# A change to a kernel

A Trainium2 kernel in raw Bass. Each change is traced through the code before it is run; then its result is given, and at the end why.

## The kernel

This version passes the check below. Parts that the changes do not touch are left out, as marked.

~~~python
from contextlib import ExitStack
import numpy as np
import concourse.bass as bass
from concourse import mybir
F32 = mybir.dt.float32
F32R = mybir.dt.float32r
ALU = mybir.AluOpType
ACT = mybir.ActivationFunctionType
AX_X = mybir.AxisListType.X
P = 128
B, C, H, W = 4, 256, 64, 64
CB = C // P
# ... lines 13 to 17 left out
SPX = SH * SW
HALF = SPX // 2
# ... lines 20 to 22 left out
MID1 = 64
STEPS = 4 * B
# ... lines 25 to 59 left out
DRAIN = STEPS - LAG
# ... lines 61 to 79 left out
def build(nc, x, w1, b1, w2, b2, v1, g1, c1, v2, g2, c2, v3, g3, c3, out):
    bands = nc.dram_tensor("bands", (BANDS,), F32, kind="Internal").ap()
    x1_dram = nc.dram_tensor("x1_dram", (STEPS, CB, P, SPX), F32, kind="Internal").ap()
    y1_dram = nc.dram_tensor("y1_dram", (STEPS, MID1, SPX), F32, kind="Internal").ap()
    top = ExitStack()
    with top:
        def sem(name):
            return top.enter_context(nc.semaphore(name))
        def sb(stack, name, shape, dt=F32):
            return stack.enter_context(nc.sbuf_tensor(name, shape, dt))
# ... lines 90 to 95 left out
        stats1 = sb(top, "stats1", [MID1, 2 * STEPS, 6])
# ... lines 97 to 120 left out
        v1raw = sb(l0a, "v1raw", [MID1, C])
# ... lines 122 to 133 left out
        x1 = sb(l0b, "x1", [P, CB, HALF])
        x1_hi = sb(l0b, "x1_hi", [P, CB, HALF], F32R)
        x1_lo = sb(l0b, "x1_lo", [P, CB, HALF], F32R)
        y1 = sb(l0b, "y1", [MID1, 2, HALF])
        logit = sb(l0b, "logit", [P, 4, BANK])
        me = sb(l0b, "me", [P, BANK])
        mo = sb(l0b, "mo", [P, BANK])
        probs = sb(l0b, "probs", [P, 4, 4, KK])
        raw = sb(l0b, "raw", [P, NT, PXB])
        l0b.close()
        l0r.close()
        l0.close()
        l1 = ExitStack()
        y = sb(l1, "y", [P, 8, SPX])
        v2_hi = sb(l1, "v2_hi", [P, 6, P], F32R)
        v2_lo = sb(l1, "v2_lo", [P, 6, P], F32R)
        v3_hi = sb(l1, "v3_hi", [P, 2, C], F32R)
        v3_lo = sb(l1, "v3_lo", [P, 2, C], F32R)
        v3raw = sb(l1, "v3raw", [P, CB, 2, MID1])
        v2raw = sb(l1, "v2raw", [MID1, 2, MID1 * 9])
        stats = sb(l1, "stats", [P, 16, 6])
        mv = sb(l1, "mv", [P, 16])
        scale = sb(l1, "scale", [P, 4])
        shift = sb(l1, "shift", [P, 4])
        l0d = ExitStack()
        xq2 = sb(l0d, "xq2", [P, 4, CB, 8, W])
        xT2_hi = sb(l0d, "xT2_hi", [P, NT, C], F32R)
        xT2_lo = sb(l0d, "xT2_lo", [P, NT, C], F32R)
        band2_hi = sb(l0d, "band2_hi", [P, NT, WIN, SW], F32R)
        band2_lo = sb(l0d, "band2_lo", [P, NT, WIN, SW], F32R)
# ... lines 164 to 169 stand in the diff
        h2_lo = sb(h2s, "h2_lo", [P, 8, SPX], F32R)
        stats3 = sb(h2s, "stats3", [P, CB, 32, 6])
        h2s.close()
        h1_hi = sb(l1, "h1_hi", [P, B, 2, SH + 1, SW + 2], F32R)
        h1_lo = sb(l1, "h1_lo", [P, B, 2, SH + 1, SW + 2], F32R)
        x1in = sb(l1, "x1in", [P, X1_SLOTS, 4, SPX])
        l1.close()
        outs = [y[:, 4 * k:4 * k + 4, :].rearrange("p i e -> p (i e)").rearrange("p (r c) -> p r c", c=W) for k in range(2)]
        zeroed, consts, masked = sem("zeroed"), sem("consts"), sem("masked")
        small_loaded, bn_loaded, w1_loaded = sem("small_loaded"), sem("bn_loaded"), [sem("w1_loaded0"), sem("w1_loaded1")]
        bands_zero, edge_done = sem("bands_zero"), sem("edge_done")
        prep_pe, prep_dve = sem("prep_pe"), sem("prep_dve")
        weff_done, whi_done, wf_done, wlo_done = sem("weff_done"), sem("whi_done"), sem("wf_done"), sem("wlo_done")
        v1_hi_done, v1_lo_done = sem("v1_hi_done"), sem("v1_lo_done")
        wmade, wsum_hi_done, wsum_lo_done = sem("wmade"), sem("wsum_hi_done"), sem("wsum_lo_done")
        x_loaded = [sem(f"x_loaded{i}") for i in range(XBUFS)]
        pads_done, a_done, b_done, c_done = sem("pads_done"), sem("a_done"), sem("b_done"), sem("c_done")
        sig_dve, sig_pool, sig_step = sem("sig_dve"), sem("sig_pool"), sem("sig_step")
        sig_hi_done, sig_lo_done, chunk_done = sem("sig_hi_done"), sem("sig_lo_done"), sem("chunk_done")
        comb_done, spilled, add_done = sem("comb_done"), sem("spilled"), sem("add_done")
        max_done, sub_done, exp_done = sem("max_done"), sem("sub_done"), sem("exp_done")
        norm_done, probs_done = sem("norm_done"), sem("probs_done")
        scattered, raw_loaded = sem("scattered"), [sem("raw_loaded0"), sem("raw_loaded1")]
        bt_done, band_hi_done, band_lo_done = sem("bt_done"), sem("band_hi_done"), sem("band_lo_done")
        xq_loaded = [sem("xq_loaded0"), sem("xq_loaded1")]
        xq2_loaded = [sem(f"xq2_loaded{i}") for i in range(4)]
        xt_done, xT_hi_done, xT_lo_done = sem("xt_done"), sem("xT_hi_done"), sem("xT_lo_done")
# ... lines 197 to 203 stand in the diff
        relu1, h1_hi_done, h1_lo_done = sem("relu1"), sem("h1_hi_done"), sem("h1_lo_done")
        relu2, h2_hi_done, h2_lo_done, h2_lo_pool = sem("relu2"), sem("h2_hi_done"), sem("h2_lo_done"), sem("h2_lo_pool")
        c2_done, c2_copied, c2_stat = sem("c2_done"), sem("c2_copied"), sem("c2_stat")
        c3_done, c3_stat = sem("c3_done"), sem("c3_stat")
        f_done, f_added, f_out = sem("f_done"), sem("f_added"), sem("f_out")
        x1_back = [sem(f"x1_back{k}") for k in range(X1_SLOTS)]
        out_stored = [sem("out_stored0"), sem("out_stored1")]
        block = top.enter_context(nc.Block())
        def schedule(q):
            conv = q // 2 if q < 2 * PAIRS else None
            first = SLOTS * q
            image = q - LAG if 0 <= q - LAG < STEPS else None
            tail = q - LAG - 1 if 0 <= q - LAG - 1 < STEPS else None
            coming = q - LAG + 1 if 0 <= q - LAG + 1 < STEPS else None
            soft = q // 2 - 1 if q % 2 == 0 and 0 <= q // 2 - 1 < PAIRS else None
            return conv, first, image, tail, coming, soft
        def positions(flat, off, step):
            return bass.AP(tensor=flat.tensor, offset=flat.offset + off,
                           ap=[list(flat.ap[0]), [step, 4 * JN], [4 * JN * step, 8], [1, 2]])
        def packed(flat):
            return flat.rearrange("p (m g b) -> p m g b", g=8, b=2)
        def every_fourth(flat, t):
            return flat[:, 2 * t:2 * t + 8 * SH * JN - 6].rearrange("p (m b) -> p m b", b=2)[:, ::4, :]
        def xflat(i):
            return xbuf[:, i % XBUFS, :]
        def made(eng, k):
            eng.wait_ge(sig_pool if chunk_of(k)[1] in BY_POOL else sig_dve, signals(k))
# ... lines 231 to 245 left out
        def wait_slot(eng, g, t):
# ... lines 247 to 251 left out
            elif t >= 4:
                eng.wait_ge(unit_done, len(UNITS) * g + last_unit(t - 4) + 1)
            elif g:
                eng.wait_ge(unit_done, len(UNITS) * (g - 1) + last_unit(t + 4) + 1)
        def band_at(g, t):
            if g >= DRAIN:
                return band2_hi[:, t, :, :], band2_lo[:, t, :, :]
            return band_hi[:, t % 4, :, :], band_lo[:, t % 4, :, :]
        def xT_pair(g, pt):
            if g >= DRAIN:
                return xT2_hi[:, 2 * pt:2 * pt + 2, :], xT2_lo[:, 2 * pt:2 * pt + 2, :]
            at = (NT * g + 2 * pt) % XT_SLOTS
            return xT_hi[:, at:at + 2, :], xT_lo[:, at:at + 2, :]
        def wait_xT(eng, g, pt):
            if g >= DRAIN:
                if g > DRAIN:
                    eng.wait_ge(unit_done, len(UNITS) * (g - 1) + last_unit(2 * pt + 1) + 1)
                else:
                    eng.wait_ge(chunk_done, NCHUNK)
                return
            before = NT * g + 2 * pt + 1 - XT_SLOTS
            if before >= 0:
                eng.wait_ge(unit_done, len(UNITS) * (before // NT) + last_unit(before % NT) + 1)
        def late(g, h):
            return 2 * g + h >= 2 * DRAIN - 1
        def second(g, h):
            return g >= DRAIN and h == 1
        def psX(g, h):
# ... lines 280 to 285 stand in the diff
            return None if second(g, h) else 2 * g + h
        turns = []
        def take(kind, g, i):
            late = [t for t in turns if t[4]]
            now = (kind, g, i) == ("proj", DRAIN - 1, 1) or g >= DRAIN
            turns.append((kind, g, i, (2, 5, 6, 7)[len(late) % 4] if now else 5 + len(turns) % 3, now))
        for q in range(2 * PAIRS):
            conv, first, image, tail, coming, soft = schedule(q)
            for kind, of, i in (("band", image, 0), ("x", image, 0), ("band", image, 1), ("band", image, 2),
                                ("proj", tail, 1), ("x", image, 1), ("band", image, 3), ("band", image, 4),
                                ("x", image, 2), ("band", image, 5), ("band", image, 6), ("x", image, 3),
                                ("band", image, 7), ("proj", image, 0)):
                if of is not None:
                    take(kind, of, i)
        for g in range(DRAIN, STEPS):
            if g == DRAIN + 1:
                take("proj", g - 1, 1)
            for t in range(NT):
                if t % 2 == 0:
                    take("x", g, t // 2)
                if t == 2 and g != DRAIN + 1:
                    take("proj", g - 1, 1)
                take("band", g, t)
            take("proj", g, 0)
        take("proj", STEPS - 1, 1)
        turn_of = {t[0:3]: n for n, t in enumerate(turns)}
        def turn_bank(kind, g, i):
            return ps[:, turns[turn_of[kind, g, i]][3], :]
        def take_bank(eng, kind, g, i):
            n = turn_of[kind, g, i]
            held = [t for t in turns[0:n] if t[3] == turns[n][3]]
            if held:
# ... lines 318 to 320 left out
                elif before == "x":
                    eng.wait_ge(xT_lo_done, 4 * gb + ib + 1)
                else:
                    eng.wait_ge(y1_done, 2 * gb + ib + 1)
# ... lines 325 to 327 left out
            return turn_bank(kind, g, i)
# ... lines 329 to 338 left out
        def v2_of(rows, ty):
            at = (ty % 2) * 3 * MID1
            return psR[ty // 2][rows, at:at + 3 * MID1].rearrange("p (t m) -> p t m", m=MID1)
        def v2_blocks(v):
            even, odd = slice(0, MID1), slice(MID1, P)
# ... lines 344 to 346 left out
        def _(sp):
# ... lines 348 to 383 left out
            def load_xq(g, pt):
                if g == DRAIN + 1:
                    sp.wait_ge(chunk_done, NCHUNK)
                elif g > DRAIN + 1:
                    sp.wait_ge(xt_done, 4 * (g - 1) + pt + 1)
                elif pt >= 2:
                    sp.wait_ge(xt_done, 4 * g + pt - 1)
                elif g:
# ... lines 392 to 401 left out
            def spill(s, first):
                sp.wait_ge(comb_done, comb(s, C_ZERO - 1 if first == 1 else C_INF))
                if s:
                    sp.wait_ge(add_done, 2 * s)
                cols = slice(1, 3) if first == 1 else slice(0, 4, 3)
                sp.dma_start(up[0:P - 2, cols, :], logit[2:P, cols, 0:3 * KP]).then_inc(spilled, 16)
                sp.dma_start(dn[2:P, cols, :], logit[0:P - 2, cols, BANK - 3 * KP:BANK]).then_inc(spilled, 16)
            def scatter(s):
                sp.wait_ge(probs_done, s + 1)
                for h in range(2):
                    if s:
                        sp.wait_ge(raw_loaded[h], 16 * 2 * s)
                n = (K - 1) * SW + K
                for row in range(4):
                    dst = bass.AP(tensor=bands.tensor, offset=32 * row * PXSTRIDE + (row + 1) * SW - PAD,
                                  ap=[[TSTRIDE, P], [8 * PXSTRIDE + 1, 4], [1, n]])
                    sp.dma_start(dst, wide[:, :, row, 0:n]).then_inc(scattered, 16)
            def load_raw(g, h):
                sp.wait_ge(scattered, 64 * (g // 2 + 1))
                if g:
                    sp.wait_ge(bt_done, NT * (g - 1) + (5 if h == 0 else NT))
                else:
                    sp.wait_ge(chunk_done, 1)
                src = bass.AP(tensor=bands.tensor, offset=(8 * h + g % 2) * TSTRIDE,
                              ap=[[PXSTRIDE, P], [2 * TSTRIDE, 4], [1, PXB]])
                sp.dma_start(raw[:, 4 * h:4 * h + 4, :], src).then_inc(raw_loaded[h], 16)
            def store_y(g):
# ... lines 429 to 440 stand in the diff
                if soft is not None:
                    spill(soft, 0)
                if image is not None:
                    load_xq(image, 2)
                if q % 2 == 1 and conv is not None:
                    load_x(2 * conv + XBUFS)
                if tail is not None:
                    store_y(tail)
                if image is not None:
                    load_xq(image, 3)
                if soft is not None:
                    scatter(soft)
                if q % 2 == 1 and conv is not None:
                    load_x(2 * conv + 1 + XBUFS)
                    spill(conv, 1)
                if coming is not None:
                    load_xq(coming, 0)
                    load_raw(coming, 0)
                if coming is not None:
                    load_xq(coming, 1)
                    load_raw(coming, 1)
            def load_v():
                sp.wait_ge(chunk_done, NCHUNK)
                sp.wait_ge(comb_done, COMBOS * PAIRS)
                for g in range(2):
                    sp.dma_start(v3raw[:, :, g, :], v3.rearrange("(b p) m x y -> p b (m x y)", p=P)).then_inc(v_loaded, 16)
                    sp.dma_start(v2raw[:, g, :], v2.rearrange("o i y x -> o (i y x)")).then_inc(v_loaded, 16)
            for q in range(2 * PAIRS):
                half(q)
            spill(PAIRS - 1, 0)
            load_v()
            for pt in (2, 3):
                load_xq(DRAIN, pt)
            for pt in range(4):
                load_xq(DRAIN + 1, pt)
            store_y(DRAIN - 1)
            scatter(PAIRS - 1)
            for h in range(2):
                load_raw(DRAIN + 1, h)
            store_y(DRAIN)
            for h in range(2):
                for pt in (2 * h, 2 * h + 1):
                    load_xq(DRAIN + 2, pt)
                load_raw(DRAIN + 2, h)
            for i in range(4):
                load_y(i)
            store_y(DRAIN + 1)
            for i in range(4, STEPS - LAG):
                load_y(i)
            store_y(DRAIN + 2)
            for h in range(2):
                sp.wait_ge(x1_stored[h], 16 * STEPS)
            def load_x1(u):
                n, cb = u // 2, u % 2
# ... lines 495 to 501 stand in the diff
                store_out(sp, u)
                if u + X1_SLOTS < 8:
                    load_x1(u + X1_SLOTS)
            for k in range(2):
                sp.wait_ge(out_stored[k], 16 * 8)
        @block.gpsimd
        def _(pool):
            for t in (ident[:, :], gavg[:, :], up[:, :, :], dn[:, :, :], smx[:, :, :]):
                pool.memset(t, 0.0).then_inc(consts, 1)
            for t in (ones[:, :], inside[:, :, :]):
                pool.memset(t, 1.0).then_inc(consts, 1)
            pool.memset(bias[:, :], 0.0).then_inc(consts, 1)
            for c0, c1 in ((0, 2 * PAD), (2 * PAD + W, XC)):
                pool.memset(xbuf[:, :, 0:SH * XC].rearrange("p i (r c) -> p i r c", c=XC)[:, :, :, c0:c1], 0.0).then_inc(consts, 1)
            pool.memset(xbuf[:, :, SH * XC:XLEN], 0.0).then_inc(consts, 1)
            pool.wait_ge(consts, 11)
            puts = [(ident[:, :], 1.0, 0), (gavg[:, :], 0.5, 0), (gavg[:, :], 0.5, 64), (gavg[:, :], 0.5, -64)]
            for i, (t, value, off) in enumerate(puts):
                if i:
                    pool.wait_ge(masked, i)
                pool.affine_select(out=t, in_=t, compare_op=ALU.not_equal, fill=value, base=off, pattern=[[-1, P]],
                                   channel_multiplier=1).then_inc(masked, 1)
            pool.wait_ge(masked, len(puts))
            pool.memset(wide[:, :, :, :], 0.0).then_inc(zeroed, 1)
            def signal(k):
                s, point, cb = chunk_of(k)
                if point not in BY_POOL:
# ... lines 529 to 533 left out
                pool.tensor_tensor(whole[:, k % TBUFS, :].rearrange("p (m b) -> p m b", b=2), two[:, :, 1, :], two[:, :, 0, :],
                                   ALU.add if point == ONE else ALU.subtract).then_inc(sig_pool, 1)
# ... lines 536 to 562 left out
                if 0 < k < NCHUNK - RING + 2:
                    sig_lo(k + RING - 2)
                if 0 < k < NCHUNK - RING + 1:
                    signal(k + RING - 1)
                for i in range(2 * PAIRS):
                    if i and k == chunk_at(i // 2, TWO, i % 2) - RING + 4:
                        c_of(i)
                    if k == chunk_at(i // 2, INF, i % 2) - RING + 2:
                        pads(i)
            signal(1)
            sig_lo(0)
            signal(2)
            sig_lo(1)
            sig_lo(2)
            for i in range(5):
                filter_lo(i)
            c_of(0)
            for i in range(5, CB * len(WHOLES)):
                if i == 15:
                    sig_lo(3)
                    signal(4)
                filter_lo(i)
            for k in range(NCHUNK):
                slot(k)
            pool.wait_ge(chunk_done, NCHUNK)
            pool.wait_ge(sig_lo_done, NCHUNK)
            for t in (v2_hi, v2_lo, v3_hi, v3_lo):
                pool.memset(t[:, :, :].bitcast(F32), 0.0).then_inc(corners, 1)
            pool.wait_ge(unit_done, len(UNITS) * STEPS)
            pool.wait_ge(y_done, 2 * STEPS)
            pool.wait_ge(x1_stored[1], 16 * STEPS)
            for i, (a, e) in enumerate(((1, 0), (0, SH))):
                if i:
                    pool.wait_ge(borders, 2)
                for t in (h1_hi, h1_lo):
                    pool.memset(t[64 * a:64 * a + 64, :, :, e, 1:SW + 1].bitcast(F32), 0.0).then_inc(borders, 1)
            pool.wait_ge(borders, 4)
            for t in (h1_hi, h1_lo):
                for e in (0, SW + 1):
                    pool.memset(t[:, :, :, :, e:e + 1].bitcast(F32), 0.0).then_inc(borders, 1)
            for i in range(H2_DVE, 8):
                pool.wait_ge(h2_hi_done, i + 1)
                pool.tensor_tensor(h2_lo[:, i, :], y[:, i, :], h2_hi[:, i, :].bitcast(F32), ALU.subtract
                                   ).then_inc(h2_lo_pool, 1)
        @block.scalar
        def _(act):
            def copy(dst, src):
                return act.activation(dst, src, ACT.Copy)
            act.wait_ge(prep_pe, 3)
            for kb in range(CB):
                copy(v1pack[:, kb, 0:MID1], psXT[:, kb * MID1:(kb + 1) * MID1]).then_inc(v1_hi_done, 1)
            act.wait_ge(consts, 11)
            def sig_hi(k):
                made(act, k)
                if k >= RING:
                    act.wait_ge(chunk_done, k - RING + 1)
                copy(split(k, 0), positions(whole[:, k % TBUFS, :], 0, 2)).then_inc(sig_hi_done, 1)
            def whole_hi(i):
                cb, j = divmod(i, len(WHOLES))
                act.wait_ge(wmade, MADE[6] * cb + WHOLE_AT[j])
                copy(w_hi[:, cb, WHOLES[j], :], wsum[:, i % 3, :]).then_inc(wsum_hi_done, 1)
            for i in range(CB * K):
                cb, v = divmod(i, K)
                act.wait_ge(weff_done, i + 1)
                if v in DIRECT:
                    copy(w_hi[:, cb, DIRECT[v], :], psW[i % 4][:, 0:NF]).then_inc(whi_done, 1)
                if cb:
                    act.wait_ge(wmade, MADE[3] if v <= 3 else MADE[6])
                copy(wf[:, v, :], psW[i % 4][:, 0:NF]).then_inc(wf_done, 1)
# ... lines 632 to 643 left out
            def x_hi(g, h):
                act.wait_ge(unit_done, len(UNITS) * g + (5 if h == 0 else 10))
                if before_half(g, h):
                    act.wait_ge(y_done, before_half(g, h))
                for cb in range(CB):
                    copy(x1_of(g, h)[1][:, cb, :], psX(g, h)[cb]).then_inc(x1_hi_done, 1)
            def x_out(g, h):
                if g > DRAIN:
                    act.wait_ge(x1_stored[h], 16 * g)
                elif h == 1 and g < DRAIN:
                    act.wait_ge(x1_stored[0], 16 * (g + 1))
                elif h == 0 and g:
                    act.wait_ge(x1_stored[1], 16 * g)
                for cb in range(CB):
                    if late(g, h):
                        act.wait_ge(x1_lo_done, 4 * g + 2 * h + cb + 1)
                    copy(x1_of(g, h)[0][:, cb, :], psX(g, h)[cb]).then_inc(x1_done, 1)
                act.wait_ge(x1_done, 4 * g + 2 * h + 2)
                act.dma_start(x1_dram[g][:, :, h * HALF:(h + 1) * HALF].rearrange("b p e -> p b e"),
                              x1_of(g, h)[0][:, :, :]).then_inc(x1_stored[h], 16)
            def xT(g, pt):
                act.wait_ge(xt_done, 4 * g + pt + 1)
                wait_xT(act, g, pt)
                copy(xT_pair(g, pt)[0], turn_bank("x", g, pt).rearrange("p (t c) -> p t c", c=C)).then_inc(xT_hi_done, 1)
            def bandhi(g, t):
                act.wait_ge(bt_done, NT * g + t + 1)
                wait_slot(act, g, t)
                lo, hi = band_cols(t)
# ... lines 672 to 680 stand in the diff
                act.activation(probs[:, :, :, 1:KK], probs[:, :, :, 1:KK], ACT.Exp).then_inc(exp_done, 1)
            def half(q):
                conv, first, image, tail, coming, soft = schedule(q)
                for part in range(2 * SLOTS):
                    if part == 0 and tail is not None:
                        x_hi(tail, 1)
                        x_out(tail, 1)
                    if image is not None:
                        if part in (0, 2, 4):
                            bandhi(image, part // 2)
                        if part in (1, 5, 8):
                            xT(image, part // 3)
                        if part == 6:
                            bandhi(image, 3)
                        if part == 7:
                            bandhi(image, 4)
                        if part == 9:
                            bandhi(image, 5)
                        if part == 10:
                            bandhi(image, 6)
                        if part == 11:
                            x_hi(image, 0)
                            x_out(image, 0)
                    if part == 6 and tail is not None:
                        yhalf(tail, 1)
                    if part == 6 and soft is not None:
                        exponentials(soft)
                    if part == 12 and image is not None:
# ... lines 709 to 729 left out
                    if t == 7:
                        x_hi(g, 0)
                    bandhi(g, t)
                x_out(g, 0)
                yhalf(g, 0)
            def prepare():
                act.wait_ge(corners, 4)
                act.wait_ge(vt_done, 2)
                for a in range(2):
                    rows = slice(64 * a, 64 * a + 64)
                    for dst, ty in v2_blocks(v2_hi)[3 * a:3 * a + 3]:
                        copy(dst, v2_of(rows, ty)).then_inc(v_hi_done, 1)
                    copy(v3_hi[rows, a, :], psR[1][rows, C:2 * C]).then_inc(v_hi_done, 1)
            for q in range(2 * PAIRS):
                half(q)
            for g in range(DRAIN, STEPS):
                drain(g)
            x_hi(STEPS - 1, 1)
            yhalf(STEPS - 1, 1)
            x_out(STEPS - 1, 1)
            def root(i, k):
                act.wait_ge(bn_dve, k)
                act.activation(mv[:, 8:10], mv[:, 6:8], ACT.Sqrt).then_inc(bn_act, 1)
            root(1, BN1_ROOT)
            act.wait_ge(bn_dve, BN1_END)
            act.wait_ge(y_loaded, 16 * (STEPS - LAG))
            act.wait_ge(unit_done, len(UNITS) * STEPS)
# ... lines 757 to 763 stand in the diff
                    copy(h1_part(h1_hi, i, a), y_part(i, a)).then_inc(h1_hi_done, 1)
            act.wait_ge(h1_lo_done, 16)
            for k in range(16):
                act.wait_ge(c2_done, k + 1)
                copy(y[:, k // 2, (k % 2) * HALF:(k % 2 + 1) * HALF], ps[:, k % 8, :]).then_inc(c2_copied, 1)
            root(2, BN2_ROOT)
            act.wait_ge(bn_dve, BN2_END)
            for i in range(8):
                if i == 0:
                    act.wait_ge(c2_copied, 16)
                act.activation(y[:, i, :], y[:, i, :], ACT.Relu, bias=shift[:, 1:2], scale=scale[:, 1:2]).then_inc(relu2, 1)
                act.wait_ge(relu2, i + 1)
                copy(h2_hi[:, i, :], y[:, i, :]).then_inc(h2_hi_done, 1)
            root(3, BN3_ROOT)
            act.wait_ge(bn_dve, BN3_END)
            for u in range(8):
                cb = u % 2
                for k in range(8):
                    h, a, b = k // 4, (k // 2) % 2, k % 2
                    act.wait_ge(f_added, 8 * u + k + 1)
                    if u >= 2 and k % 4 == 0:
                        act.wait_ge(out_stored[u % 2], 16 * (2 * (u // 2 - 1) + 2))
                    act.activation(outs[u % 2][:, 32 * h + a:32 * h + 32:2, b::2],
                                   x1in[:, u % X1_SLOTS, 2 * a + b, h * HALF:(h + 1) * HALF].rearrange("p (r c) -> p r c", c=SW),
                                   ACT.Relu, bias=shift[:, 2 + cb:3 + cb]).then_inc(f_out, 1)
        @block.tensor
        def _(pe):
# ... lines 791 to 797 left out
            for kb in range(CB):
                pe.transpose(psXT[:, kb * MID1:(kb + 1) * MID1], v1raw[:, kb * P:(kb + 1) * P],
                             ident[0:MID1, 0:MID1]).then_inc(prep_pe, 1)
# ... lines 801 to 865 left out
            def unit(g, i):
# ... lines 867 to 871 left out
                elif first and g:
# ... lines 873 to 886 left out
            def proj(g, h):
                bank = take_bank(pe, "proj", g, h)
# ... lines 889 to 895 left out
            def half(q):
                conv, first, image, tail, coming, soft = schedule(q)
                for part in range(2 * SLOTS + 1):
# ... lines 899 to 903 left out
                    if part == 5 and tail is not None:
                        proj(tail, 1)
                    if image is not None:
# ... lines 907 to 928 left out
                        if part == 14:
                            unit(image, 6)
                            proj(image, 0)
# ... lines 932 to 935 left out
            def drain(g):
                if g == DRAIN + 1:
                    proj(g - 1, 1)
                    prepare()
                for t in range(NT):
                    if t % 2 == 0:
                        x_T(g, t // 2)
                    if t == 2 and g != DRAIN + 1:
                        proj(g - 1, 1)
# ... lines 945 to 948 left out
                proj(g, 0)
                for i in (7, 8, 9):
                    unit(g, i)
            def prepare():
# ... lines 953 to 955 left out
                for k in range(2):
                    for t in range(6 - 3 * k):
                        mm = pe.transpose(psR[k][:, t * MID1:(t + 1) * MID1], v2raw[:, :, 6 * k + t::9],
                                          ident[0:MID1, 0:MID1])
# ... lines 960 to 965 left out
            for g in range(DRAIN, STEPS):
                drain(g)
            proj(STEPS - 1, 1)
# ... lines 969 to 972 left out
            pe.matmul(ps[:, 7, 0:2], gavg[0:MID1, :], mv[0:MID1, 0:2], start=True, stop=True).then_inc(bn_pe, 1)
# ... lines 974 to 993 left out
            def last(k, cb, a, sub, h):
                return mm3(ps[:, k % 8, :], v3_hi[:, a, cb * P:(cb + 1) * P], v3_lo[:, a, cb * P:(cb + 1) * P],
                           h2_hi[:, sub, h * HALF:(h + 1) * HALF], h2_lo[:, sub, h * HALF:(h + 1) * HALF], True, True)
            for k in range(64):
# ... lines 998 to 1000 left out
                elif k % 8 == 0:
# ... lines 1002 to 1014 left out
        def _(dve):
# ... lines 1016 to 1019 left out
            for i, cols in enumerate((ident[:, 14::16], ident[:, 0::16], ident[:, 0:16], ident[:, P - 16:P],
                                      ident[:, 15::16], ident[:, 1::16])):
                dve.tensor_reduce(edge[:, i:i + 1], cols, AX_X, ALU.add).then_inc(edge_done, 1)
            dve.wait_ge(edge_done, 6)
            dve.tensor_tensor(edge[:, 0:2], edge[:, 0:2], edge[:, 4:6], ALU.add).then_inc(edge_done, 1)
            dve.wait_ge(edge_done, 7)
            dve.tensor_scalar(edge[:, 0:4], edge[:, 0:4], -1.0, 1.0, ALU.mult, ALU.add).then_inc(edge_done, 1)
# ... lines 1027 to 1041 left out
            for kb in range(CB):
                minus(v1pack[:, kb, MID1:P], psXT[:, kb * MID1:(kb + 1) * MID1],
                      v1pack[:, kb, 0:MID1].bitcast(F32)).then_inc(v1_lo_done, 1)
# ... lines 1045 to 1048 left out
            def filter_op(out, factor, a, b):
                if counted[0]:
                    dve.wait_ge(wmade, counted[0])
                dve.scalar_tensor_tensor(out=out, in0=a, scalar=factor, in1=b, op0=ALU.mult, op1=ALU.add).then_inc(wmade, 1)
# ... lines 1053 to 1063 left out
            def signal(k):
# ... lines 1065 to 1072 left out
                def make(factor, a, b, done):
                    dve.scalar_tensor_tensor(out=dst, in0=a, scalar=factor, in1=b, op0=ALU.mult, op1=ALU.add).then_inc(done, 1)
# ... lines 1075 to 1085 left out
            def a_of(i):
# ... lines 1087 to 1090 left out
                dve.scalar_tensor_tensor(out=flat[:, 0:n], in0=flat[:, 0:n], scalar=-2.0, in1=flat[:, 2:n + 2],
                                         op0=ALU.mult, op1=ALU.add).then_inc(a_done, 1)
            def b_of(i):
# ... lines 1094 to 1097 left out
                dve.scalar_tensor_tensor(out=pairs2.rearrange("p (m c) -> p m c", c=4), in0=a, scalar=-0.25, in1=b,
                                         op0=ALU.mult, op1=ALU.add).then_inc(b_done, 1)
# ... lines 1100 to 1121 left out
            def combine(s, i):
# ... lines 1123 to 1134 left out
                elif i < C_HALF:
# ... lines 1136 to 1142 left out
                dve.scalar_tensor_tensor(out=dst, in0=m, scalar=factor, in1=src, op0=ALU.mult, op1=ALU.add).then_inc(comb_done, 1)
            def softmax_top(s):
                dve.wait_ge(spilled, 64 * (s + 1))
                dve.wait_ge(comb_done, COMBOS * (s + 1))
                for i, (t, r0) in enumerate(((up, 4), (dn, 3))):
# ... lines 1148 to 1150 left out
                    dve.scalar_tensor_tensor(out=part, in0=t[:, :, :], scalar=edge[:, i:i + 1], in1=part,
                                             op0=ALU.mult, op1=ALU.add).then_inc(add_done, 1)
# ... lines 1153 to 1161 left out
            def softmax_end(s):
                dve.wait_ge(exp_done, 2 * s + 2)
                m = smx[:, 0:2, :].rearrange("p i (w r) -> p i w r", r=4)
                dve.tensor_reduce(m[:, 0], probs[:, :, :, :], AX_X, ALU.add).then_inc(norm_done, 1)
# ... lines 1166 to 1168 left out
                part = me[:, 0:16 * K].rearrange("p (w r v) -> p w r v", r=4, v=K)
                dve.tensor_tensor(part, m[:, 1].unsqueeze(3).to_broadcast([P, 4, 4, K]),
                                  inside[:, :, :].unsqueeze(2).to_broadcast([P, 4, 4, K]), ALU.mult).then_inc(norm_done, 1)
                dve.wait_ge(norm_done, 3 * s + 3)
                if s:
                    dve.wait_ge(scattered, 64 * s)
                dve.tensor_tensor(wide.rearrange("p w r (u c) -> p (w r) u c", c=SW)[:, :, :, 0:K],
                                  probs.rearrange("p w r (u v) -> p (w r) u v", v=K),
                                  me[:, 0:16 * K].rearrange("p (m v) -> p m v", v=K).unsqueeze(2).to_broadcast([P, 16, K, K]),
                                  ALU.mult).then_inc(probs_done, 1)
            def x_lo(g, h):
                for cb in range(CB):
                    dve.wait_ge(x1_hi_done if late(g, h) else x1_done, 4 * g + 2 * h + cb + 1)
                    if cb == 0 and before_half(g, h):
                        dve.wait_ge(y_done, before_half(g, h))
                    minus(x1_of(g, h)[2][:, cb, :], psX(g, h)[cb], x1_of(g, h)[1][:, cb, :].bitcast(F32)).then_inc(x1_lo_done, 1)
            def xT(g, pt):
                dve.wait_ge(xT_hi_done, 4 * g + pt + 1)
                wait_xT(dve, g, pt)
                hi, lo = xT_pair(g, pt)
                minus(lo, turn_bank("x", g, pt).rearrange("p (t c) -> p t c", c=C), hi.bitcast(F32)).then_inc(xT_lo_done, 1)
            def bandlo(g, t):
                dve.wait_ge(band_hi_done, NT * g + t + 1)
                wait_slot(dve, g, t)
                lo, hi = band_cols(t)
                at = band_at(g, t)
                minus(by_fours(at[1][:, band_rows(t), :]), window_of(turn_bank("band", g, t)[:, lo:hi]),
# ... lines 1196 to 1204 stand in the diff
                          {0: (C_TWO, C_TWO + 1), 2: (C_TWO + 2, C_TWO + 3), 4: (C_HALF, C_HALF + 1, C_HALF + 2), 6: (C_HALF + 3,),
                           8: (C_MHALF, C_MHALF + 1), 10: (C_MHALF + 2, C_MHALF + 3), 12: (C_ZERO,)})
                for part in range(2 * SLOTS):
                    if part == 0 and soft is not None:
                        combine(soft, C_INF)
                    if part in (0, 7) and tail is not None:
                        y_out(tail, part // 7)
                    if image is not None:
                        if part in (1, 3, 5):
                            bandlo(image, part // 2)
                        if part in (2, 6, 9):
                            xT(image, (2, 6, 9).index(part))
                        if part in (7, 8):
                            bandlo(image, part - 4)
                        if part in (10, 11):
                            bandlo(image, part - 5)
                    if part == 2 and tail is not None:
                        x_lo(tail, 1)
                    if part == 12 and image is not None:
                        x_lo(image, 0)
                        xT(image, 3)
                    if conv is not None:
                        for i in combos.get(part, ()):
                            combine(conv, i)
                    if part == 4 and soft is not None:
                        softmax_top(soft)
                    if part == 7 and soft is not None:
# ... lines 1232 to 1274 left out
            for g in range(DRAIN, STEPS):
                drain(g)
            y_out(STEPS - 1, 0)
            x_lo(STEPS - 1, 1)
            y_out(STEPS - 1, 1)
            done = [0]
            def link(op):
                done[0] += 1
                op.then_inc(bn_dve, 1)
                dve.wait_ge(bn_dve, done[0])
            def affine(i, width, var, mean, gamma, beta, roots):
                link(dve.tensor_scalar(mv[:, 6:8], var, EPS, None, ALU.add))
                dve.wait_ge(bn_act, roots)
                sc, sh = scale[:, i:i + width], shift[:, i:i + width]
                link(dve.reciprocal(mv[:, 10:12], mv[:, 8:10]))
                link(dve.tensor_tensor(sc, mv[:, 10:10 + width], gamma, ALU.mult))
                link(dve.tensor_tensor(mv[:, 12:12 + width], mean, sc, ALU.mult))
                link(dve.tensor_tensor(sh, beta, mv[:, 12:12 + width], ALU.subtract))
            def norm(i, pes):
                link(dve.bn_aggr(mv[:, 0:2], stats[:, :, :].rearrange("p k e -> p (k e)")))
                dve.wait_ge(bn_pe, pes)
                link(dve.tensor_copy(mv[:, 2:3], ps[:, 7, 0:1]))
                link(dve.tensor_tensor(mv[:, 3:4], mv[:, 0:1], mv[:, 2:3], ALU.subtract))
                link(dve.scalar_tensor_tensor(out=mv[:, 4:5], in0=mv[:, 3:4], scalar=mv[:, 3:4], in1=mv[:, 1:2],
                                              op0=ALU.mult, op1=ALU.add))
                dve.wait_ge(bn_pe, pes + 1)
                link(dve.tensor_copy(mv[:, 5:6], ps[:, 7, 0:1]))
                affine(i, 1, mv[:, 5:6].to_broadcast([P, 2]), mv[:, 2:3], bn[:, 2 * i:2 * i + 1],
                       bn[:, 2 * i + 1:2 * i + 2], i + 1)
            dve.wait_ge(bn_loaded, 16 * 12)
            dve.wait_ge(y1_stat, 2 * STEPS)
            dve.wait_ge(x1_stored[0], 16 * STEPS)
            dve.wait_ge(x1_stored[1], 16 * STEPS)
            link(dve.bn_aggr(mv[0:MID1, 0:2], stats1[:, :, :].rearrange("p k e -> p (k e)")))
            dve.wait_ge(bn_pe, 1)
            link(dve.tensor_scalar(mv[:, 2:4], ps[:, 7, 0:2], 2.0, None, ALU.mult))
            affine(0, 1, mv[:, 3:4].to_broadcast([P, 2]), mv[:, 2:3], bn[:, 0:1], bn[:, 1:2], 1)
            for i in range(8):
                for a in range(2):
                    dve.wait_ge(h1_hi_done, 2 * i + a + 1)
                    minus(h1_part(h1_lo, i, a), y_part(i, a), h1_part(h1_hi, i, a).bitcast(F32)).then_inc(h1_lo_done, 1)
            for k in range(16):
                dve.wait_ge(c2_copied, k + 1)
                dve.bn_stats(stats[:, k, :], y[:, k // 2, (k % 2) * HALF:(k % 2 + 1) * HALF]).then_inc(c2_stat, 1)
            dve.wait_ge(c2_stat, 16)
            norm(1, 2)
            for i in range(H2_DVE):
                dve.wait_ge(h2_hi_done, i + 1)
                minus(h2_lo[:, i, :], y[:, i, :], h2_hi[:, i, :].bitcast(F32)).then_inc(h2_lo_done, 1)
            for k in range(64):
                dve.wait_ge(c3_done, k + 1)
                dve.bn_stats(stats3[:, k % 2, k // 2, :], ps[:, k % 8, :]).then_inc(c3_stat, 1)
            dve.wait_ge(c3_stat, 64)
            for cb in range(CB):
                link(dve.bn_aggr(mv[:, 2 * cb:2 * cb + 2], stats3[:, cb, :, :].rearrange("p k e -> p (k e)")))
            affine(2, 2, mv[:, 1:4:2], mv[:, 0:4:2], bn[:, 4:6], bn[:, 6:8], 3)
            for k in range(64):
                u, h, sub = k // 8, (k // 4) % 2, k % 4
                cb = u % 2
                if k % 8 == 0:
                    dve.wait_ge(x1_back[u % X1_SLOTS], 16 * (u // X1_SLOTS + 1))
                dve.wait_ge(f_done, k + 1)
                part = x1in[:, u % X1_SLOTS, sub, h * HALF:(h + 1) * HALF]
                dve.scalar_tensor_tensor(out=part, in0=ps[:, k % 8, :], scalar=scale[:, 2 + cb:3 + cb], in1=part,
                                         op0=ALU.mult, op1=ALU.add).then_inc(f_added, 1)
BN1_STAT, BN1_ROOT, BN1_END = 1, 3, 7
BN2_MEAN, BN2_VAR, BN2_ROOT, BN2_END = 8, 11, 13, 17
BN3_ROOT, BN3_END = 20, 24
# ... lines 1343 to 1357 left out
~~~

## The check

Each version is built for the chip and then run in the instruction-level simulator with its race detector on. The run must end, and the outputs must be finite and agree with the reference within bounds. A version can fail by a data race, a semaphore race, a deadlock, NaN or inf, wrong values, a read of memory that it has not written, or a refusal by the build. The simulator fills memory that was never written with NaN and refuses most reads of bytes that still belong to an earlier tile.

## Change 1, to the kernel above

~~~diff
--- before.py
+++ after.py
@@ -164,6 +164,7 @@
         x1_2 = sb(l0d, "x1_2", [P, CB, HALF])
         x1_2_hi = sb(l0d, "x1_2_hi", [P, CB, HALF], F32R)
         x1_2_lo = sb(l0d, "x1_2_lo", [P, CB, HALF], F32R)
+        y1_2 = sb(l0d, "y1_2", [MID1, 2, HALF])
         l0d.close()
         h2s = ExitStack()
         h2_hi = sb(h2s, "h2_hi", [P, 8, SPX], F32R)
@@ -197,7 +198,7 @@
         unit_done, x1_hi_done, x1_done, x1_lo_done = sem("unit_done"), sem("x1_hi_done"), sem("x1_done"), sem("x1_lo_done")
         y_done, yhalf_done, y1_done = sem("y_done"), sem("yhalf_done"), sem("y1_done")
         y1_stat = sem("y1_stat")
-        x1_stored, y1_stored = [sem("x1_stored0"), sem("x1_stored1")], sem("y1_stored")
+        x1_stored, y1_stored = [sem("x1_stored0"), sem("x1_stored1")], [sem("y1_stored0"), sem("y1_stored1")]
         v_loaded = sem("v_loaded")
         y_loaded, borders, corners, vt_done, v_hi_done, v_lo_done = sem("y_loaded"), sem("borders"), sem("corners"), sem("vt_done"), sem("v_hi_done"), sem("v_lo_done")
         bn_dve, bn_pe, bn_act = sem("bn_dve"), sem("bn_pe"), sem("bn_act")
@@ -280,6 +281,8 @@
             return [ps[:, 0, :], ps[:, 1, :]] if second(g, h) else [ps[:, 3, :], ps[:, 4, :]]
         def x1_of(g, h):
             return (x1_2, x1_2_hi, x1_2_lo) if second(g, h) else (x1, x1_hi, x1_lo)
+        def y1_of(g):
+            return y1_2 if g >= DRAIN and g % 2 else y1
         def before_half(g, h):
             if g > DRAIN:
                 return 2 * g + h - 1
@@ -429,12 +432,12 @@
                 sp.wait_ge(y1_done, 2 * g + 2)
                 n, a, b = g // 4, (g // 2) % 2, g % 2
                 if g >= STEPS - LAG:
-                    sp.dma_start(y[64 * a:64 * a + 64, 2 * n + b, :], y1[:, :, :].rearrange("m h e -> m (h e)")).then_inc(y1_stored, 16)
+                    sp.dma_start(y[64 * a:64 * a + 64, 2 * n + b, :], y1_of(g)[:, :, :].rearrange("m h e -> m (h e)")).then_inc(y1_stored[g % 2], 16)
                 else:
-                    sp.dma_start(y1_dram[g], y1[:, :, :].rearrange("m h e -> m (h e)")).then_inc(y1_stored, 16)
+                    sp.dma_start(y1_dram[g], y1[:, :, :].rearrange("m h e -> m (h e)")).then_inc(y1_stored[g % 2], 16)
             def load_y(i):
                 n, a, b = i // 4, (i // 2) % 2, i % 2
-                sp.wait_ge(y1_stored, 16 * (i + 1))
+                sp.wait_ge(y1_stored[i % 2], 16 * (i // 2 + 1))
                 sp.dma_start(y[64 * a:64 * a + 64, 2 * n + b, :], y1_dram[i]).then_inc(y_loaded, 16)
             def half(q):
                 conv, first, image, tail, coming, soft = schedule(q)
@@ -495,7 +498,8 @@
                 sp.dma_start(x1in[:, u % X1_SLOTS, :, :], x1_dram[4 * n:4 * n + 4, cb].rearrange("s p e -> p s e")
                              ).then_inc(x1_back[u % X1_SLOTS], 16)
             sp.wait_ge(y1_stat, 2 * STEPS)
-            sp.wait_ge(y1_stored, 16 * STEPS)
+            for h in range(2):
+                sp.wait_ge(y1_stored[h], 16 * STEPS // 2)
             for u in range(X1_SLOTS):
                 load_x1(u)
             for u in range(8):
@@ -672,9 +676,11 @@
                 copy(by_fours(band_at(g, t)[0][:, band_rows(t), :]), window_of(turn_bank("band", g, t)[:, lo:hi])).then_inc(band_hi_done, 1)
             def yhalf(g, h):
                 act.wait_ge(y_done, 2 * g + h + 1)
-                if g:
-                    act.wait_ge(y1_stored, 16 * g)
-                copy(y1[:, h, :], turn_bank("proj", g, h)[MID1:P, :]).then_inc(yhalf_done, 1)
+                if g > DRAIN:
+                    act.wait_ge(y1_stored[g % 2], 16 * (g // 2))
+                elif 0 < g < DRAIN:
+                    act.wait_ge(y1_stored[(g - 1) % 2], 16 * ((g + 1) // 2))
+                copy(y1_of(g)[:, h, :], turn_bank("proj", g, h)[MID1:P, :]).then_inc(yhalf_done, 1)
             def exponentials(s):
                 act.wait_ge(sub_done, s + 1)
                 act.activation(probs[:, :, :, 0], smx[:, 1, :].rearrange("p (w r) -> p w r", r=4), ACT.Exp, scale=-1.0).then_inc(exp_done, 1)
@@ -757,7 +763,8 @@
             act.wait_ge(x1_stored[1], 16 * STEPS)
             for i in range(8):
                 if i == 6:
-                    act.wait_ge(y1_stored, 16 * STEPS)
+                    for h in range(2):
+                        act.wait_ge(y1_stored[h], 16 * STEPS // 2)
                 act.activation(y[:, i, :], y[:, i, :], ACT.Relu, bias=shift[:, 0:1], scale=scale[:, 0:1]).then_inc(relu1, 1)
                 act.wait_ge(relu1, i + 1)
                 for a in range(2):
@@ -1196,9 +1203,9 @@
                       by_fours(at[0][:, band_rows(t), :].bitcast(F32))).then_inc(band_lo_done, 1)
             def y_out(g, h):
                 dve.wait_ge(yhalf_done, 2 * g + h + 1)
-                dve.tensor_tensor(y1[:, h, :], turn_bank("proj", g, h)[0:MID1, :], y1[:, h, :], ALU.add).then_inc(y1_done, 1)
+                dve.tensor_tensor(y1_of(g)[:, h, :], turn_bank("proj", g, h)[0:MID1, :], y1_of(g)[:, h, :], ALU.add).then_inc(y1_done, 1)
                 dve.wait_ge(y1_done, 2 * g + h + 1)
-                dve.bn_stats(stats1[:, 2 * g + h, :], y1[:, h, :]).then_inc(y1_stat, 1)
+                dve.bn_stats(stats1[:, 2 * g + h, :], y1_of(g)[:, h, :]).then_inc(y1_stat, 1)
             def half(q):
                 conv, first, image, tail, coming, soft = schedule(q)
                 combos = ({10: (C_ONE,), 12: (C_SUM, C_DIFF)} if q % 2 == 0 else
~~~

### Trace

1. The diff, hunk by hunk.
- Allocation: adds `y1_2` [64, 2, 512] fp32, 4096 bytes per partition, as the last tensor of `l0d`.
- Semaphores: `y1_stored` becomes a pair.
- `y1_of(g)`: `y1_2` for odd g >= DRAIN, else `y1`.
- `store_y`, `load_y`: increment or wait on `y1_stored[g % 2]`.
- SP before `load_x1`: waits on both, `16 * STEPS // 2` = 128 each.
- ACT `yhalf`: new waits, destination `y1_of(g)`.
- ACT relu loop, i == 6: waits on both for 128.
- DVE `y_out`: add and `bn_stats` go through `y1_of(g)`.

2. Constants. B = 4 gives STEPS = 16. SP ends with `store_y(DRAIN + 2)`, and `for g in range(DRAIN, STEPS)` covers the same images, so DRAIN = 13 and LAG = 3. SPX = 1024, HALF = 512, NT = 8. `y1_2` serves g = 13 and 15; `y1` serves 14 and everything up to 12.

3. Do the new `yhalf` waits name the right stores?
- g = 1: `y1_stored[0]` >= 16, store 0.
- g = 2: `y1_stored[1]` >= 16*(3//2) = 16, store 1.
- g = 12: `y1_stored[1]` >= 96, the six stores 1, 3, ..., 11.
- g = 13: no wait, first use of `y1_2`.
- g = 14: `y1_stored[0]` >= 112, the seven stores 0..12, so `y1` is free.
- g = 15: `y1_stored[1]` >= 112, the seven stores 1..13, so `y1_2` is free.
All of these are exact.

4. Can two stores on one semaphore be in flight together, so that a wait is met by mixed increments? Store g+2 is issued after `y1_done` 2(g+2)+2, which follows `yhalf(g+2)`. For g+2 = 14 that waited on store 12, and for 15 on store 13. Store 13 follows `y_out(12)`, hence `yhalf(12)`, hence store 11. Earlier trips wait for store g-1 each time. `load_y(i)` waits 16*(i//2+1): i = 0 gives 16, i = 12 gives 112, i = 11 gives 96. Totals are 8 per parity, 128. There is no semaphore race and no deadlock here: store 13 precedes store 15 on SP, and `store_y(DRAIN)` needs only `y1_done` 28.

5. Are the operands legal? `y_out` reads one PSUM tensor and one SBUF tensor, starting at partition 0 both; same shape as before. The first write of `y1_2` is `yhalf(13, h)`, before `y_out` reads it.

6. Does `y1_2` overlay something live from below? `l0d` overlays the closed `l0` stacks, whose sizes are left out. By `yhalf(13, 0)` ACT has passed `wait_xT(13)`, which waits `chunk_done` NCHUNK, so the convolution buffers are finished. Whether the extra 4 KiB reaches into `l0r` or `l0b` cannot be formed from the printed lines.

7. What overlays `y1_2` from later? Offsets from the base of `l1`: y 32768; v2 pair 6144; v3 pair 4096; v3raw 1024; v2raw 4608; stats 384; mv 64; scale and shift 32. The sum is 49120. `l0d` and, after it closes, `h1_hi` both start at about that offset. In `l0d`: xq2 16384, xT2 pair 16384, band2 pair 2*8*WIN*32*4 = 2048*WIN, x1_2 trio 12288. So `y1_2` starts at about 94176 + 2048*WIN. `h1_hi` and `h1_lo` are 4*2*33*34*4 = 35904 each, so they cover about 49120 to 120928.

8. WIN is not printed. The waits `MADE[6] * cb` and the tap index v below K point to K = 7, and a window for a tile of four rows of 32 pixels is 4 + K - 1 = 10 rows. Then `y1_2` covers about 114656 to 118752, wholly in `h1_lo` (about 85024 to 120928). The overlap holds for any WIN up to 13. Only a larger WIN would place it in `x1in`.

9. Who writes `h1_lo` first? The Pool engine: `pool.memset(t[:, :, :, :, e:e + 1]...)` for e = 0 and 33, on all 128 partitions. Each row of `h1_lo` is 136 bytes, so 4096 bytes hold the border columns of about thirty rows. The row memsets also touch the span: `y1_2` is at offset 29632 in `h1_lo`, across blocks 6 and 7 of 4488 bytes, and the e = 32 row of block 6 and e = 0 row of block 7 lie inside it on partitions 0 to 63.

10. What does Pool wait for before that? `unit_done` 10*16, `y_done` 32 and `x1_stored[1]` 256. There is no wait on `yhalf_done`, `y1_done`, `y1_stat` or `y1_stored`. Does `x1_stored[1]` imply them? ACT's order at the end is `x_hi(15, 1)`, `yhalf(15, 1)`, `x_out(15, 1)`, so ACT's copy into `y1_2` is issued before. `x_out(15, 1)` waits `x1_lo_done` up to 64, which DVE raises in `x_lo(STEPS - 1, 1)`. DVE's next work is `y_out(STEPS - 1, 1)`: a read and write of `y1_2[:, 1, :]`, then `bn_stats`. Nothing leading to `x1_stored[1]` = 256 includes them. The SP store of image 15, which reads `y1_2` after `y1_done` 32, is equally outside the chain.

11. Is the older `x1_2` in the same place? Yes, and the Pool wait on `x1_stored[1]` covers it, after the final DMA read, with `x1_lo_done` inside the chain. The old `y1` lay in `l0b`, elsewhere in the printed layout, and that wait was never written to cover it.

12. Other late writers: DVE's `h1_lo` parts come after its own `bn_stats`. Blocks 6 and 7 are i = 6 and 7, and ACT waits both `y1_stored` at 128 before i = 6, so these are ordered against store 15. SP's `x1in` loads wait both too. Only the Pool memsets are open.

13. Weighing. Semaphore counts and parity close everywhere. The fault is the unordered overlap of Pool's border memsets of `h1_lo` with DVE's `y_out(15, 1)` and the SP store of `y1_2`. The Trainium skill's architecture page says engines run in parallel and synchronize only through semaphores, and unsynced access to one memory is a real hazard. On timing, the x1 store's roughly 2 µs may hide it, but a race detector needs an ordering and there is none. The forecast is a data race; wrong values are a lesser second possibility.

Verdict before the run: it fails with a data race (chance of passing: 7 in 100).

### Result

The version failed with a data race.

~~~text
RaceCondition: Single-core race (core 0)
WRITE(h1_lo) without proper synchronization with prior op READ(y1_2) that updates y1_stored1 to 128, but this WRITE only waited on y1_stored1 >= 112. The prior op is SDMA packets on HWDGE queue of SP (qSPDynamicHW) engines 0,1,2,3,4,5,6,7,8,9,10,11,12,13,14,15 (#292 on engine 0).
Prior Instruction I-570 :  SP DMACopy wait:S[y1_done]>=32 out=[dt.float32@y_set+531456:[[8192, 64], [1, 1024]]] in=[dt.float32@y1_2_set:[[1024, 64], [1, 1024]]] queue=qSPDynamicHW mode=Copy oob_is_err=True cce_op=AluOpType.bypass single_packet=False ant_dge_precooked=False  update:S[y1_stored1]+=16
Current Instruction I-1137 :  PL Memset out=[dt.float32@h1_lo_set+1089:[[8976, 64], [1122, 8], [1, 32]]] mode=Const constant=0  update:S[borders]++1
~~~

## Trying a fix

Steps 10 and 13 found this. The READ of `y1_2`, raising `y1_stored1` to 128, is image 15's store; the WRITE is Pool's row memset at 32*34 + 1 = 1089 of `h1_lo`, ordered only after 112, store 13. Pool must await 128, and `y1_stat` 32 for `bn_stats`.

~~~diff
--- before.py
+++ after.py
@@ -596,4 +596,6 @@
             pool.wait_ge(y_done, 2 * STEPS)
             pool.wait_ge(x1_stored[1], 16 * STEPS)
+            pool.wait_ge(y1_stored[1], 16 * STEPS // 2)
+            pool.wait_ge(y1_stat, 2 * STEPS)
             for i, (a, e) in enumerate(((1, 0), (0, SH))):
                 if i:
~~~

Count 128 is the eighth odd store, which follows the add through `y1_done` 32; `y1_stat` 32 covers the last `bn_stats`. Both counts are final totals, and no printed producer of them waits on `borders`, so no deadlock should follow. Later writers of `h1_lo` and `x1in` already wait. The remaining risk is a left-out line or a later fault that this race hid. Chance of passing: 90 in 100.

The patched version passed the check.

The run confirms that the two waits close the reported race and that no later fault shows (the patched version was not run on a chip). The patch cures the fault and keeps `y1_2` and the paired semaphore. Pool's border memsets no longer overlap the last store and statistics, even the row memsets on partitions 64 to 127, which `y1_2` does not use. No run tested the `y1_stat` wait alone. "Later writers of `h1_lo` and `x1in` already wait" is too wide: ACT's explicit waits for 128 stand only at `i == 6`, so safety of the earlier `h1_lo` parts rests on the left-out `h1_part` and `WIN`.

## Why change 1 failed

The deciding rule is on the Trainium skill's architecture page: engines run in parallel and only semaphores order them. Before the change the last image passed through `y1` in `l0b`. The printed lines do not place `y1`, but that version passed the check although Pool did not wait on its last store. The change puts the last image in `y1_2`, under `h1_lo`, and leaves Pool's waits as they were. On a chip a zero could replace some of image 15's values; the x1 store's latency may usually hide this (not run).

The trace in hindsight. Step 10 decided it: Pool's waits imply neither the store nor `bn_stats`. The run confirmed the store; the `bn_stats` pair was never reported, but the patched version orders it.

Step 9 is false twice. It answers "Who writes `h1_lo` first?" with the column memsets, but the row memsets come first in the code. It also puts the "e = 0 row of block 7" on "partitions 0 to 63", but `(1, 0)` means a = 1, partitions 64 to 127.

Step 8 guesses WIN = 10. Its "Only a larger WIN would place it in `x1in`" is too narrow: `x1in` starts at about 120928, and with a WIN of 12 or 13 the end of `y1_2` would already reach into it. Step 11's "elsewhere in the printed layout" has no support, since the lines that would place `l0b` are left out. Step 12's "Only the Pool memsets are open" rests on that guess and on the unseen `h1_part`. The pass shows no other race in this layout, but it does not prove the guess. The overlap with `h1_lo` itself holds for any WIN up to 13.

To carry over. When a new buffer joins a stack whose space is reused later, list the first writers of the overlaying tensors. Check that each one is ordered, by its own waits or through other engines, after the new buffer's last reads and writes, the outgoing DMA and late statistics included.
